# Transformer block with windowed attention and a ternary-weight feed-forward layer

A Trainium2 kernel in raw Bass, and a series of changes to it. Each change is traced through the code, then its result is given.

The kernel handles 8192 tokens in 16 chunks of 512. Each engine walks the same list of slots and runs every step whose slot formula matches, so normalisation and projections of one chunk, attention of another and the feed-forward part of a third are interleaved. Attention takes 256 score steps: the vector engine finds maxima and transposes, ScalarE takes exponentials, gpsimd splits the transposed probabilities into the high and low parts `th` and `tl`, and TensorE multiplies them with the values. The attention output `osum` is multiplied by inverse row sums in `o_norm` and split into `oT[0]` and `oT[1]`, where the last half of the last chunk uses ScalarE and the vector engine instead of gpsimd. Nothing orders the engines but semaphores, whose waits count increments by step number, with `USE` and `SPLIT` numbering the steps of the output and feed-forward stage.

## The inputs

The reference program's inputs, by name, type and shape:

~~~text
L0_attn_hidden: float32 [4, 2048, 256]
L0_attn_Wq: float32 [256, 256]
L0_attn_Wk: float32 [256, 256]
L0_attn_Wv: float32 [256, 256]
L0_attn_Wo: float32 [256, 256]
L0_ffn_W1: float32 [1024, 256]
L0_ffn_b1: float32 [1024]
L0_ffn_W2: float32 [256, 1024]
L0_ffn_b2: float32 [256]
~~~

## The kernel

This version passes the check below. Parts that the changes do not touch are left out, as marked.

~~~python
import concourse.bass as bass
from concourse import mybir
from contextlib import ExitStack
TOK, D, F = 8192, 256, 1024
CH = 512
NCH = TOK // CH
PER_BATCH = 2048 // CH
NQ = NCH * 16
NEG = -1e30
BIG = 61440.0
NX = 6
PARTS = ((0, 0), (1, 0), (0, 1))
WS = 256.0
V_LATE = 10
A_T, A_Q, A_K, A_V = (1, 2), (5, 14), (6, 15), (10, 13)
A_STATS, A_RSTD, A_NORM = (-24, -14), -12, (-7, -6)
N_STATS, N_RSTD, N_NORM = ((-14, 1, 11), (-13, 2, 17)), (-12, 3, 21), ((-5, 7, 23), (-3, 9, 22))
Q_DMA, K_DMA, V_DMA, A_CARRY = (7, 20), (15, 22), 17, 1
C_WO, C_STATS, C_RSTD = (8, 11), (10, 14), (12, 16)
C_T, C_F, C_Y = (12, 17), (14, 20), (18, 25)
E_WO, E_T = (C_WO[0], C_T[0]), (C_T[0], C_Y[0])
OUT_DMA, X_DMA = (23, 29), 36
X_LATE = (8, 17, 25)
PV_LAG, O_ADD, O_SPLIT = 8, 9, 15
R_INV, R_PARK, R_WIDEN, R_MUL = 9, 10, 11, 13
L_MAX, L_EXP, L_TURN, L_PART = 0, 1, 2, 3
E_VALUES, E_MUL, E_SPLIT = 0, 13, (19, 14)
NP = 3
V_CLEAR = (15, 18, 22, 26)
W_ABS, W_TERNARY, W_FOLD = (1, 2, 3, 4), (6, 8, 10, 12, 14, 16, 18, 20), (15, 16, 17, 18, 19, 20)
SLOTS = range(-44, NQ + 48)
def chunk_at(n, pos, first):
    c, r = divmod(n - pos, 16)
    c += first
    return c if r == 0 and 0 <= c < NCH else None
def stage_a(n, pos):
    return chunk_at(n, pos, 1)
def norm_at(n, pos, front):
    c = stage_a(n, pos)
    return 1 + front.index(n) if n in front else c if c == 0 or c and c > len(front) else None
def v_at(n, t):
    c = stage_a(n, A_V[t])
    return c if t else 1 if n == V_LATE else None if c == 1 else c
def spread(n, pos, soonest):
    c = stage_a(n, pos)
    return 0 if n == soonest - 16 else c or None
def stage_c(n, pos, end=None):
    c = chunk_at(n, pos, -1)
    if end in (None, pos):
        return c
    return NCH - 1 if chunk_at(n, end, -1) == NCH - 1 else None if c == NCH - 1 else c
def pair_at(n, lag):
    h, r = divmod(n - lag, 8)
    return divmod(h, 2) if r == 0 and 0 <= h < 2 * NCH else None
def group_at(n, lag):
    g, r = divmod(n - lag, 4)
    return g if r == 0 and 0 <= g < 4 * NCH else None
def split_at(n):
    if n == 16 * NCH - 16 + E_SPLIT[0]:
        return NCH - 1, 0
    if n == 16 * NCH - 8 + E_SPLIT[1]:
        return NCH - 1, 1
    ct = pair_at(n, O_SPLIT)
    return None if ct and ct[0] == NCH - 1 else ct
def mul_at(n):
    if n == 16 * NCH - 8 + E_MUL:
        return NCH - 1, 1
    ct = pair_at(n, R_MUL)
    return None if ct == (NCH - 1, 1) else ct
def values_at(n, lag):
    last = 4 * NCH - 1
    if n == 4 * last + lag - E_VALUES:
        return last
    gg = group_at(n, lag) or None
    return 0 if n == lag + 2 else None if gg == last else gg
def _turns():
    pos = {("C", "wo0"): C_WO[0], ("C", "wo1"): C_WO[1]}
    for h in range(2):
        pos["C", f"t{h}"] = C_T[h]
        pos["C", f"y{h}"] = C_Y[h]
        for f in range(4):
            pos["C", f"f{h}{f}"] = C_F[h] + f
    for i, p in enumerate((A_T[0], A_T[1], A_Q[0], A_K[0], A_V[0], A_V[1], A_Q[1], A_K[1])):
        pos["A", i] = p
    late = {("C", NCH - 1, "wo1"): E_WO[1] + 0.5, ("C", NCH - 1, "t1"): E_T[1] - 0.5}
    order = [(V_LATE if (stage, c, name) == ("A", 1, 4) else 16 * (c + (1 if stage == "C" else -1)) + late.get((stage, c, name), p), stage == "A", i, stage, c, name)
             for c in range(NCH) for i, ((stage, name), p) in enumerate(pos.items())]
    turn, holder, nxt = {}, {}, 0
    for slot, _, _, stage, c, name in sorted(order):
        nxt = nxt + 1 if slot >= W_FOLD[5] + 2 else (nxt + 1) % 2
        bank = 4 + nxt % 4
        if stage == "A" and c == 0 and 2 <= name < 6:
            bank = name - 2
        turn[stage, c, name] = bank, holder.get(bank)
        holder[bank] = stage, c, name
    names = [key[1:] for key in turn if key[0] == "C"]
    split = [key for key in names if key[1][0] in "tf"]
    return turn, {key: i for i, key in enumerate(names)}, {key: i for i, key in enumerate(split)}
TURN, USE, SPLIT = _turns()
def build(nc, x_d, wq_d, wk_d, wv_d, wo_d, w1_d, b1_d, w2_d, b2_d, identf_d, maskf_d, smask_d, kmask_d, out_d):
    f32, f16, b16 = mybir.dt.float32, mybir.dt.float16, mybir.dt.bfloat16
    ALU, ACT, AX = mybir.AluOpType, mybir.ActivationFunctionType, mybir.AxisListType
    x_t = x_d.rearrange("b s d -> (b s) d").rearrange("(c t p) d -> c p t d", p=128, t=4)
    out_t = out_d.rearrange("b s d -> (b s) d").rearrange("(c t p) d -> c p t d", p=128, t=4)
    with ExitStack() as ctx:
        def sb(name, shape, dt):
            return ctx.enter_context(nc.sbuf_tensor(name, shape, dt))
        def sem(name):
            return ctx.enter_context(nc.semaphore(name))
# ... lines 110 to 164 left out
        parked = [nc.dram_tensor(f"parked{t}", (2, 128, 32), f32, kind="Internal").ap() for t in range(2)]
        banks = [ctx.enter_context(nc.psum_tensor(f"ps{i}", [128, 512], f32)) for i in range(8)]
# ... lines 167 to 175 left out
        s_sc, s_pv, s_a, s_c = sem("s_sc"), sem("s_pv"), sem("s_a"), sem("s_c")
        s_wp, s_tp, s_gt, s_fp = sem("s_wp"), sem("s_tp"), sem("s_gt"), sem("s_fp")
        s_mx, s_rd, s_rt, s_on, s_tr = sem("s_mx"), sem("s_rd"), sem("s_rt"), sem("s_on"), sem("s_tr")
        s_alo, s_cdv, s_osum = sem("s_alo"), sem("s_cdv"), sem("s_osum")
        s_stA, s_agA, s_mvA, s_xnA = sem("s_stA"), sem("s_agA"), sem("s_mvA"), sem("s_xnA")
        s_stC, s_agC, s_mvC, s_xnC = sem("s_stC"), sem("s_agC"), sem("s_mvC"), sem("s_xnC")
        s_const, s_wlo, s_fc = sem("s_const"), sem("s_wlo"), sem("s_fc")
        s_xn0 = sem("s_xn0")
        s_gs, s_thr, s_tb, s_td = sem("s_gs"), sem("s_thr"), sem("s_tb"), sem("s_td")
        s_fe, s_ht = sem("s_fe"), sem("s_ht")
        s_ex, s_ahi, s_chi = sem("s_ex"), sem("s_ahi"), sem("s_chi")
        s_oc, s_whi, s_abs, s_mask = sem("s_oc"), sem("s_whi"), sem("s_abs"), sem("s_mask")
        s_lo, s_powA, s_rsA, s_powC, s_rsC = (
            sem("s_lo"), sem("s_powA"), sem("s_rsA"), sem("s_powC"), sem("s_rsC"))
        s_car, s_oh, s_ol, s_hp = sem("s_car"), sem("s_oh"), sem("s_ol"), sem("s_hp")
        d_s, d_km, s_zk, s_zm, s_kw = sem("d_s"), sem("d_km"), sem("s_zk"), sem("s_zm"), sem("s_kw")
        s_bz, s_bh, s_bias, s_zq, s_zv = sem("s_bz"), sem("s_bh"), sem("s_bias"), sem("s_zq"), sem("s_zv")
        nat = {n: xs[2 + i // 2][:, 2 * (i % 2):2 * (i % 2) + 2, :] for i, n in enumerate("qkvo")}
        n1, n2 = (vb[2][:, 2 * i:2 * i + 2].rearrange("p m a b c d e -> p (m a b c d e)").bitcast(f32) for i in range(2))
# ... lines 195 to 199 left out
        def by_four(bank):
            return bank[:, :].rearrange("p (b q) -> p q b", b=4)
        def a_bank(c, w):
            return banks[TURN["A", c, w - 8 * c][0]]
        def c_bank(c, name):
            return banks[TURN["C", c, name][0]]
# ... lines 206 to 240 left out
        NQD, NKD = (12, 8), (2, 1)
        block = ctx.enter_context(nc.Block())
        @block.sync
        def _(e):
            def place_v(c, m):
                b = c % 3
                e.wait_ge(s_alo, 8 * c + 6)
                e.wait_ge(s_zv, min(c, 2) + 1)
                if c >= 3:
                    e.wait_ge(s_pv, 4 * (c - 1))
                for h in range(4):
                    src = vd[32 * m:32 * m + 32, :, :, h].rearrange("p t v d g -> p (t v) (d g)")
                    dst = vb[b][32 * h:32 * h + 32, m, :, :, h].rearrange("p t v d g -> p (t v) (d g)")
                    e.dma_start(dst, src).then_inc(d_v[b], 16)
            e.dma_start(xs[0][:, 0:2, :], x_t[0][:, 0:2, :]).then_inc(d_x[0], 16)
            e.dma_start(identf[:, :], identf_d).then_inc(d_id, 16)
            e.dma_start(kmask, kmask_d).then_inc(d_km, 16)
            e.dma_start(smask, smask_d).then_inc(d_s, 16)
            for t in range(2):
                e.dma_start(nat["q"][:, t, :], wq_d[128 * t:128 * t + 128].rearrange("(g r) d -> r g d", g=2)
                            ).then_inc(d_w["q"], 16)
            for n, d in (("k", wk_d), ("v", wv_d)):
                e.dma_start(nat[n], d.rearrange("(t p) d -> p t d", p=128)).then_inc(d_w[n], 16)
            e.dma_start(pr[1][:, :], maskf_d).then_inc(d_m, 16)
            e.wait_ge(s_bz, 1)
            for r in (0, 32):
                e.dma_start(bt[0][r:r + 1, :], b1_d.rearrange("(a n) -> a n", a=1)).then_inc(d_b, 16)
                e.dma_start(bt[1][r:r + 1, :], b2_d.rearrange("(a n) -> a n", a=1)).then_inc(d_b, 16)
            e.dma_start(n1, w1_d.rearrange("(t p) d -> p t d", p=128)).then_inc(d_w["1"], 16)
            e.dma_start(n2, w2_d.rearrange("(t p) f -> p t f", p=128)).then_inc(d_w["2"], 16)
            for n in SLOTS:
                for t in range(2):
                    c = spread(n, Q_DMA[t], A_Q[t] + 2)
                    if c is not None:
                        place_q(e, c, t, ((0, 1, 2, 3), (0, 1, 2, 3), (0, 1, 2, 3) if c or t else (2, 3)))
                    c = spread(n, K_DMA[t], A_K[t] + 2)
                    if c is not None:
                        place_k(e, c, t, (0, 1) if c or t else (1,))
                c = spread(n, V_DMA, 17)
                if c is not None:
                    for m in range(4):
                        place_v(c, m)
        @block.gpsimd
        def _(e):
# ... lines 285 to 293 left out
            def mask_queries():
                e.wait_ge(d_s, 16)
                e.tensor_copy(qm[:, :, :, :, :].rearrange("p g a j b -> p (g a) (j b)").bitcast(f32),
                              pr[0][:, 0:256].unsqueeze(1).to_broadcast([128, 8, 256])).then_inc(s_zm, 1)
# ... lines 298 to 304 left out
            def clear_values(b, m):
                ins = e.memset(vb[b][:, m].rearrange("p a b c d e -> p (a b c d e)").bitcast(f32), 0.0)
                if m == 3:
                    ins.then_inc(s_zv, 1)
            def biases():
                e.wait_ge(d_b, 64)
                e.tensor_copy(bp[:, 0:F], bt[0][:, :])
                e.tensor_copy(bp[:, F:], bt[1][:, :]).then_inc(s_bh, 1)
            def rstd_a(c):
                m = c % 2
                e.wait_ge(s_mvA, c + 1)
                if c >= 2:
                    e.wait_ge(s_xnA, 2 * c - 2)
                e.tensor_tensor(rstdA[m][:, :], veA[:, :], mhalf[:, :], ALU.pow).then_inc(s_powA, 1)
                e.wait_ge(s_powA, c + 1)
                e.tensor_tensor(shiftA[m][:, :], meanA[:, :], rstdA[m][:, :], ALU.mult).then_inc(s_rsA, 1)
            def rstd_c(h):
                m = h % 2
                e.wait_ge(s_mvC, h + 1)
                if h >= 2:
                    e.wait_ge(s_xnC, h - 1)
                e.tensor_tensor(rstdC[m][:, :], veC[:, :], mhalf[:, 0:2], ALU.pow).then_inc(s_powC, 1)
                e.wait_ge(s_powC, h + 1)
                e.tensor_tensor(shiftC[m][:, :], meanC[:, :], rstdC[m][:, :], ALU.mult).then_inc(s_rsC, 1)
            def o_norm(c, t):
                e.wait_ge(d_r[t], 16 * (c + 1))
                e.wait_ge(s_osum, 4 * c + 2 * t + 2)
                e.tensor_tensor(osum[:, t, :], osum[:, t, :], rwide[t][:, :], ALU.mult).then_inc(s_on, 1)
            def o_split(c, t):
                e.wait_ge(s_on, 2 * c + t + 1)
                if c >= 1:
                    e.wait_ge(s_c, USE[c - 1, "wo1"] + 1)
                e.tensor_copy(oT[0][:, t, :], osum[:, t, :]).then_inc(s_oh, 1)
                e.wait_ge(s_oh, 2 * c + t + 1)
                e.tensor_tensor(oT[1][:, t, :], osum[:, t, :], oT[0][:, t, :], ALU.subtract).then_inc(s_ol, 1)
            def c_norm(c, u):
                h = 2 * c + u
                e.wait_ge(s_rsC, h + 1)
                if h >= 1:
                    e.wait_ge(s_c, USE[(h - 1) // 2, f"t{(h - 1) % 2}"] + 1)
                for t in range(2):
                    ins = e.tensor_scalar(xnC[:, t, 0:D - 1], xs[c % NX][:, 2 * u + t, 0:D - 1], rstdC[u][:, t:t + 1],
                                          shiftC[u][:, t:t + 1], ALU.mult, ALU.add)
                ins.then_inc(s_xnC, 1)
            def low(n):
                g = n // 4
                o = slice(384 * (n % 4), 384 * (n % 4) + 384)
                e.wait_ge(s_tr, n + 1)
                if g >= 2:
                    e.wait_ge(s_pv, g - 1)
                e.tensor_copy(th[g % 2][:, o], pt[n % 3][:, :]).then_inc(s_hp, 1)
                e.wait_ge(s_hp, n + 1)
                e.tensor_tensor(tl[g % 2][:, o], pt[n % 3][:, :], th[g % 2][:, o], ALU.subtract).then_inc(s_lo, 1)
            for n in SLOTS:
                if n == SLOTS[0]:
# ... lines 360 to 365 left out
                        clear_values(0, m)
                    biases()
                if n == -9:
                    for m in range(4):
                        clear_values(1, m)
                for h in range(2):
                    c = stage_c(n, C_RSTD[h])
                    if c is not None:
                        rstd_c(2 * c + h)
                        if (c, h) != (NCH - 1, 0):
                            c_norm(c, h)
                c = norm_at(n, A_RSTD, N_RSTD)
                if c is not None:
                    rstd_a(c)
                c = stage_a(n, A_CARRY)
                if c is not None and c >= 1:
                    carry(c)
                if n in V_CLEAR:
                    m = V_CLEAR.index(n)
                    e.wait_ge(s_td, 4 if m < 2 else 8)
                    clear_values(2, m)
                if 0 <= n - L_PART < NQ:
                    low(n - L_PART)
                ct = mul_at(n)
                if ct is not None and ct != (NCH - 1, 1):
                    o_norm(*ct)
                ct = split_at(n)
                if ct is not None and ct != (NCH - 1, 1):
                    o_split(*ct)
        @block.scalar
        def _(e):
            def park_r(c, t):
                e.wait_ge(s_rt, 2 * c + t + 1)
                if c >= 1:
                    e.wait_ge(d_r[t], 16 * c)
                e.dma_start(parked[t].rearrange("g p q -> p g q"), rturn[t][:, :, :]).then_inc(d_p[t], 16)
            def widen_r(c, t):
                e.wait_ge(d_p[t], 16 * (c + 1))
                if c >= 1:
                    e.wait_ge(s_on, 2 * (c - 1) + t + 1)
                e.dma_start(rwide[t][:, :], bass.AP(tensor=parked[t].tensor, offset=0, ap=[[1024, 8], [0, 16], [1, 512]])
                            ).then_inc(d_r[t], 16)
            def store(c, u):
                e.wait_ge(s_cdv, USE[c, f"y{u}"] + 1)
                e.dma_start(out_t[c][:, 2 * u:2 * u + 2, :], xs[c % NX][:, 2 * u:2 * u + 2, :]).then_inc(d_out[c % 2], 16)
            def load_x(c):
                e.dma_start(xs[c % NX][:, :, :], x_t[c]).then_inc(d_x[c % NX], 16)
            def mask_keys():
                e.wait_ge(d_km, 16)
                for g in range(2):
                    e.activation(kw[g][:, :, :], kmask.unsqueeze(1).to_broadcast([128, 16, 96]), ACT.Copy).then_inc(s_kw, 1)
            def masks():
                e.wait_ge(d_id, 16)
                e.activation(identb[:, :], identf[:, :], ACT.Copy)
                e.wait_ge(d_m, 16)
                e.activation(maskf[:, :], pr[1][:, :], ACT.Copy).then_inc(s_mask, 1)
            def weights(ws):
                for w in ws:
                    n, t = "qkvo"[w // 2], w % 2
                    e.wait_ge(s_wp, w + 1)
                    hi, src = wT[n][0][:, t, :], banks[4 + w % 4][:, 0:256]
                    if n == "v":
                        hi, src = hi.rearrange("p (a g) -> p g a", g=4), src.rearrange("p (g a) -> p g a", g=4)
                    e.activation(hi, src, ACT.Copy,
                                 scale=WS * (0.25 if n == "q" else 1.0)).then_inc(s_whi, 1)
            def magnitudes(j):
                e.wait_ge(d_w["1" if j < 2 else "2"], 16)
                if j == 0:
                    e.wait_ge(s_bias, 1)
                w = (n1 if j < 2 else n2).rearrange("p a b -> p (a b)")[:, 1024 * (j % 2):1024 * (j % 2) + 1024]
                e.activation(junk[j], w, ACT.Abs, accum_out=gpart[:, j // 2, j % 2:j % 2 + 1]).then_inc(s_abs, 1)
            def fold_w1(j):
                cols = slice(512 * (j % 2), 512 * (j % 2) + 512)
                dst = (w1T[:, 0, cols], w1L[:, cols], w1T[:, 1, cols])[j // 2]
                e.wait_ge(s_fp, j + 1)
                e.activation(dst, cbank[0][:, :], ACT.Copy).then_inc(s_fe, 1)
            def exps(n):
                p, m, bank = pr[n % NP], negm[n % 4], sbank[n % 3]
                r = rsum[n // 8 % 2][:, n // 4 % 2, n % 4, :]
                e.wait_ge(s_mx, n + 1)
                if n >= NP:
                    e.wait_ge(s_tr, n - NP + 1)
                if n >= 16:
                    e.wait_ge(s_rd, n // 8 - 1)
                for u in range(4):
                    ins = e.activation(p[:, 96 * u:96 * u + 96], bank[:, 96 * u:96 * u + 96], ACT.Exp,
                                       bias=m[:, u:u + 1], accum_out=r[:, u:u + 1])
                ins.then_inc(s_ex, 1)
# ... lines 454 to 461 left out
            def a_t(c, k):
                w = 8 * c + k
                e.wait_ge(s_a, w + 1)
                e.activation(xTA[0][:, k, :], a_bank(c, w)[:, :], ACT.Copy).then_inc(s_ahi, 1)
            def a_q(c, t):
                w = 8 * c + 2 + 4 * t
                e.wait_ge(s_a, w + 1)
                if c >= 1:
                    e.wait_ge(d_q[t], 16 * NQD[t] * c)
                e.activation(qst[t][:, 0, :].rearrange("p (q b) -> p q b", b=4), by_four(a_bank(c, w)), ACT.Copy, scale=1 / WS).then_inc(s_ahi, 1)
            def a_k(c, t):
                w = 8 * c + 3 + 4 * t
                e.wait_ge(s_a, w + 1)
                if c >= 2:
                    e.wait_ge(s_car, 2 * (c - 2) + t + 1)
                    for g in (2 * t, 2 * t + 1):
                        e.wait_ge(d_k[g], 16 * NKD[g // 2] * (c - 1))
                e.activation(kst[c % 2][t][:, 0, 64:], a_bank(c, w)[:, :], ACT.Copy, scale=1 / WS).then_inc(s_ahi, 1)
            def a_v(c, u):
                w = 8 * c + 4 + u
                e.wait_ge(s_a, w + 1)
                if c >= 1:
                    e.wait_ge(d_v[(c - 1) % 3], 256 * ((c - 1) // 3 + 1))
                e.activation(vd[:, 2 * u:2 * u + 2, 0].rearrange("p t h d g -> p t (h d g)"),
                             a_bank(c, w)[:, :].rearrange("p (a b) -> p a b", b=256), ACT.Copy, scale=1 / WS).then_inc(s_ahi, 1)
            def o_copy(gg):
                e.wait_ge(s_pv, gg + 1)
                e.activation(ohalf[:, :], pvbank[0:64, :], ACT.Copy).then_inc(s_oc, 1)
            def c_t(c, h):
                e.wait_ge(s_c, USE[c, f"t{h}"] + 1)
                e.activation(xTC[0][:, :, :].rearrange("p a b -> p (a b)"), c_bank(c, f"t{h}")[:, :],
                             ACT.Copy).then_inc(s_chi, 1)
            def c_f(c, h, f):
                e.wait_ge(s_c, USE[c, f"f{h}{f}"] + 1)
                e.activation(hT[0][:, 2 * f:2 * f + 2, :].rearrange("p a b -> p (a b)"), c_bank(c, f"f{h}{f}")[:, :],
                             ACT.Relu).then_inc(s_chi, 1)
            def o_high(c, t):
                e.wait_ge(s_on, 2 * c + t + 1)
                e.wait_ge(s_c, USE[c - 1, "wo1"] + 1)
                e.activation(oT[0][:, t, :], osum[:, t, :], ACT.Copy).then_inc(s_ht, 1)
            for n in SLOTS:
                if n == SLOTS[0]:
                    e.dma_start(xs[0][:, 2:4, :], x_t[0][:, 2:4, :]).then_inc(d_xb, 16)
                    load_x(1)
                    e.dma_start(nat["o"], wo_d.rearrange("(t p) d -> p t d", p=128)).then_inc(d_w["o"], 16)
                    mask_keys()
                if n == -16:
                    weights(range(6))
                    e.wait_ge(s_wlo, 4)
# ... lines 511 to 533 left out
                ct = pair_at(n, R_PARK)
                if ct is not None:
                    park_r(*ct)
                ct = pair_at(n, R_WIDEN)
                if ct is not None:
                    widen_r(*ct)
                gg = values_at(n, PV_LAG + 1)
                if gg is not None:
                    o_copy(gg)
                ct = split_at(n)
                if ct is not None and ct == (NCH - 1, 1):
                    o_high(*ct)
                for h in range(2):
                    c = stage_c(n, C_T[h] + 1, E_T[h] + 1)
                    if c is not None:
                        c_t(c, h)
                    for f in range(4):
                        c = stage_c(n, C_F[h] + f + 1)
                        if c is not None:
# ... lines 553 to 559 left out
                        a_q(c, t)
                    c = stage_a(n, A_K[t] + 1)
                    if c is not None:
                        a_k(c, t)
                    c = v_at(n - 1, t)
                    if c is not None:
                        a_v(c, t)
                if 0 <= n - L_EXP < NQ:
                    exps(n - L_EXP)
                for u in range(2):
                    c = norm_at(n, A_NORM[u], N_NORM[u])
                    if c is not None and (c, u) != (0, 1):
                        a_norm(c, u)
            e.wait_ge(d_out[0], 32 * NCH // 2)
            e.wait_ge(d_out[1], 32 * NCH // 2)
        @block.vector
        def _(e):
            def consts():
                e.memset(mhalf[:, :], -0.5).then_inc(s_const, 1)
# ... lines 579 to 584 left out
            def fold_consts():
# ... lines 586 to 591 left out
                e.memset(fold[3][:, :], 0.0)
                e.memset(xnC[:, :, D - 1:D], 1.0 + 2.0 ** -12).then_inc(s_fc, 1)
                e.wait_ge(s_fc, 1)
                e.memset(fold[2][0:1, 127:128], 1.0)
                e.memset(fold[3][32:33, 127:128], 4096.0).then_inc(s_fc, 1)
            def weights(ws):
                for w in ws:
                    n, t, bank = "qkvo"[w // 2], w % 2, banks[4 + w % 4]
                    hi, lo, src = wT[n][0][:, t, :], wT[n][1][:, t, :], bank[:, 0:256]
                    if n == "v":
                        hi, lo = (z.rearrange("p (a g) -> p g a", g=4) for z in (hi, lo))
                        src = src.rearrange("p (g a) -> p g a", g=4)
                    e.wait_ge(s_whi, w + 1)
                    e.scalar_tensor_tensor(out=lo, in0=src, scalar=WS * (0.25 if n == "q" else 1.0), in1=hi,
                                           op0=ALU.mult, op1=ALU.subtract).then_inc(s_wlo, 1)
            def bias_low():
                e.wait_ge(s_bh, 1)
                e.tensor_tensor(bp[32:64, 0:F], bt[0][32:64, :], bp[32:64, 0:F], ALU.subtract)
                e.tensor_tensor(bp[32:64, F:], bt[1][32:64, :], bp[32:64, F:], ALU.subtract).then_inc(s_bias, 1)
            def sums():
                e.wait_ge(s_abs, 4)
                e.tensor_reduce(gsum[:, :], gpart[:, :, :], AX.X, ALU.add).then_inc(s_gs, 1)
            def thresholds():
                e.wait_ge(s_gt, 1)
                e.tensor_scalar(thr[:, :], cbank[0][:, 0:2], 1.0 / (D * F), 1e-5, ALU.mult, ALU.add).then_inc(s_thr, 1)
                e.wait_ge(s_thr, 1)
                e.tensor_scalar(nthr[:, :], thr[:, :], -0.5, None, ALU.mult).then_inc(s_thr, 1)
                e.wait_ge(s_thr, 2)
                e.tensor_scalar(thr[:, :], thr[:, :], 0.5, None, ALU.mult).then_inc(s_thr, 1)
                e.wait_ge(s_thr, 3)
            def ternary(j):
# ... lines 623 to 632 left out
                e.scalar_tensor_tensor(out=dst, in0=bank[:, :], scalar=thr[:, k:k + 1], in1=below[:, :],
                                       op0=ALU.is_gt, op1=ALU.subtract).then_inc(s_td, 1)
            def biggest(n):
                e.wait_ge(s_sc, n + 1)
                if n >= 4:
                    e.wait_ge(s_ex, n - 3)
                e.tensor_reduce(negm[n % 4][:, :], sbank[n % 3][:, 0:384].rearrange("p (a b) -> p a b", b=96),
                                AX.X, ALU.max, negate=True).then_inc(s_mx, 1)
            def inverse(c, t):
                e.wait_ge(s_ex, 16 * c + 8 * t + 8)
                e.reciprocal(rden[t][:, :, 0:16], rsum[t][:, :, :, :].rearrange("p g i u -> p g (i u)")).then_inc(s_rd, 1)
            def turn_inverse(c, t):
                e.wait_ge(s_rd, 2 * c + t + 1)
                if c >= 1:
                    e.wait_ge(d_p[t], 16 * c)
                e.transpose(rturn[t][:, :, :].rearrange("p g q -> p (g q)"), rden[t][:, :, :].rearrange("p g q -> p (g q)")).then_inc(s_rt, 1)
            def turn(n):
                e.wait_ge(s_ex, n + 1)
                if n >= 3:
                    e.wait_ge(s_lo, n - 2)
                e.transpose(pt[n % 3][:, :], pr[n % NP][:, :]).then_inc(s_tr, 1)
            def first_norm():
                e.wait_ge(s_rsA, 1)
# ... lines 656 to 659 left out
            def a_stats(c, u):
                e.wait_ge(d_x[c % NX], 16 * (c // NX + 1))
                if c == 0 and u:
                    e.wait_ge(d_xb, 16)
                for t in (2 * u, 2 * u + 1):
                    e.bn_stats(stA[:, t, :], xs[c % NX][:, t, :]).then_inc(s_stA, 1)
            def a_aggr(c):
                e.wait_ge(s_stA, 4 * c + 4)
# ... lines 668 to 673 left out
                e.tensor_reduce(meanA[:, :], mvA[:, :, 0:1], AX.X, ALU.max, negate=True)
                e.tensor_reduce(veA[:, :], mvA[:, :, 1:3], AX.X, ALU.add).then_inc(s_mvA, 1)
            def a_t(c, k):
                w = 8 * c + k
                e.wait_ge(s_ahi, w + 1)
                e.tensor_tensor(xTA[1][:, k, :], a_bank(c, w)[:, :], xTA[0][:, k, :],
                                ALU.subtract).then_inc(s_alo, 1)
            def a_q(c, t):
                w = 8 * c + 2 + 4 * t
                e.wait_ge(s_ahi, w + 1)
                hi, lo = (qst[t][:, v, :].rearrange("p (q b) -> p q b", b=4) for v in range(2))
                e.scalar_tensor_tensor(out=lo, in0=by_four(a_bank(c, w)), scalar=1 / WS, in1=hi,
                                       op0=ALU.mult, op1=ALU.subtract).then_inc(s_alo, 1)
            def a_k(c, t):
                w = 8 * c + 3 + 4 * t
                hi, lo = (kst[c % 2][t][:, v, 64:] for v in range(2))
                e.wait_ge(s_ahi, w + 1)
                e.scalar_tensor_tensor(out=lo, in0=a_bank(c, w)[:, :], scalar=1 / WS, in1=hi,
                                       op0=ALU.mult, op1=ALU.subtract).then_inc(s_alo, 1)
            def a_v(c, u):
                w = 8 * c + 4 + u
                hi, lo = (vd[:, 2 * u:2 * u + 2, v].rearrange("p t h d g -> p t (h d g)") for v in range(2))
                e.wait_ge(s_ahi, w + 1)
                e.scalar_tensor_tensor(out=lo, in0=a_bank(c, w)[:, :].rearrange("p (a b) -> p a b", b=256),
                                       scalar=1 / WS, in1=hi, op0=ALU.mult, op1=ALU.subtract).then_inc(s_alo, 1)
            def o_add(gg):
                c, g = gg // 4, gg % 4
                e.wait_ge(s_oc, gg + 1)
                if c >= 1:
                    e.wait_ge(s_ol, 2 * (c - 1) + g // 2 + 1)
                e.tensor_tensor(osum[64 * (g % 2):64 * (g % 2) + 64, g // 2, :], pvbank[64:128, :], ohalf[:, :],
                                ALU.add).then_inc(s_osum, 1)
            def o_norm(c, t):
                e.wait_ge(d_r[t], 16 * (c + 1))
                e.wait_ge(s_osum, 4 * c + 2 * t + 2)
                e.tensor_tensor(osum[:, t, :], osum[:, t, :], rwide[t][:, :], ALU.mult).then_inc(s_on, 1)
            def o_low(c, t):
                e.wait_ge(s_ht, 1)
                e.tensor_tensor(oT[1][:, t, :], osum[:, t, :], oT[0][:, t, :], ALU.subtract).then_inc(s_ol, 1)
            def residual(c, u, name):
                x2 = xs[c % NX][:, 2 * u:2 * u + 2, :].rearrange("p a b -> p (a b)")
                e.wait_ge(s_c, USE[c, name] + 1)
                e.scalar_tensor_tensor(out=x2, in0=c_bank(c, name)[:, :], scalar=1 / WS if name[0] == "w" else 1.0,
                                       in1=x2, op0=ALU.mult, op1=ALU.add).then_inc(s_cdv, 1)
            def c_stats(c, u):
                h = 2 * c + u
                e.wait_ge(s_cdv, USE[c, f"wo{u}"] + 1)
                for t in range(2):
                    e.bn_stats(stC[:, t, :], xs[c % NX][:, 2 * u + t, :]).then_inc(s_stC, 1)
                e.wait_ge(s_stC, 2 * h + 2)
                if h >= 1:
                    e.wait_ge(s_rsC, h)
                for t in range(2):
                    ins = e.bn_aggr(mvC[:, t, 0:2], stC[:, t, :])
                ins.then_inc(s_agC, 1)
                e.wait_ge(s_agC, h + 1)
                e.tensor_reduce(meanC[:, :], mvC[:, :, 0:1], AX.X, ALU.max, negate=True)
                e.tensor_reduce(veC[:, :], mvC[:, :, 1:3], AX.X, ALU.add).then_inc(s_mvC, 1)
            def first_of_last():
                h = 2 * NCH - 2
                e.wait_ge(s_powC, h + 1)
                e.wait_ge(s_c, USE[NCH - 2, "t1"] + 1)
                for t in range(2):
                    ins = e.tensor_scalar(xnC[:, t, 0:D - 1], xs[(NCH - 1) % NX][:, t, 0:D - 1], meanC[:, t:t + 1],
                                          rstdC[0][:, t:t + 1], ALU.add, ALU.mult)
                ins.then_inc(s_xnC, 1)
            def c_t(c, h):
                e.wait_ge(s_chi, SPLIT[c, f"t{h}"] + 1)
                e.tensor_tensor(xTC[1][:, :, :].rearrange("p a b -> p (a b)"), c_bank(c, f"t{h}")[:, :],
                                xTC[0][:, :, :].rearrange("p a b -> p (a b)"),
                                ALU.subtract).then_inc(s_cdv, 1)
            def c_f(c, h, f):
                hi, lo = (hT[p][:, 2 * f:2 * f + 2, :].rearrange("p a b -> p (a b)") for p in range(2))
                e.wait_ge(s_chi, SPLIT[c, f"f{h}{f}"] + 1)
                e.scalar_tensor_tensor(out=lo, in0=c_bank(c, f"f{h}{f}")[:, :], scalar=0.0, in1=hi,
                                       op0=ALU.max, op1=ALU.subtract).then_inc(s_cdv, 1)
            for n in SLOTS:
                if n == SLOTS[0]:
# ... lines 752 to 766 left out
                if ct is not None:
                    inverse(*ct)
                if 0 <= n - L_TURN < NQ:
                    turn(n - L_TURN)
                if ct is not None:
                    turn_inverse(*ct)
                gg = values_at(n, O_ADD)
                if gg is not None:
                    o_add(gg)
                ct = mul_at(n)
                if ct is not None and ct == (NCH - 1, 1):
                    o_norm(*ct)
                ct = split_at(n)
                if ct is not None and ct == (NCH - 1, 1):
                    o_low(*ct)
                if 0 <= n - L_MAX < NQ:
                    biggest(n - L_MAX)
                for u in range(2):
                    c = stage_c(n, C_WO[u] + 1, E_WO[u] + 1)
                    if c is not None:
                        residual(c, u, f"wo{u}")
                    c = stage_c(n, C_T[u] + 1, E_T[u] + 1)
                    if c is not None:
                        c_t(c, u)
                    for f in range(4):
                        c = stage_c(n, C_F[u] + f + 1)
                        if c is not None:
                            c_f(c, u, f)
                    c = stage_c(n, C_Y[u] + 2)
                    if c is not None:
                        residual(c, u, f"y{u}")
# ... lines 798 to 812 left out
                for u in range(2):
                    c = norm_at(n, A_STATS[u], N_STATS[u])
                    if c is not None:
                        a_stats(c, u)
                        if u:
                            a_aggr(c)
                    c = stage_c(n, C_STATS[u])
                    if c is not None:
                        c_stats(c, u)
                        if (c, u) == (NCH - 1, 0):
                            first_of_last()
        @block.tensor
        def _(e):
            def weights(ws):
                for w in ws:
                    n, t, bank = "qkvo"[w // 2], w % 2, banks[4 + w % 4]
                    e.wait_ge(d_w[n], 32 if n == "q" else 16)
                    if w >= 4:
                        e.wait_ge(s_wlo, w - 3)
                    for c in range(2):
                        ins = e.transpose(bank[:, c * 128:(c + 1) * 128], nat[n][:, c, t * 128:(t + 1) * 128],
                                          identf[:, :])
                    ins.then_inc(s_wp, 1)
            def mean():
                e.wait_ge(s_gs, 1)
                e.matmul(cbank[0][:, 0:2], onesf[:, 0:128], gsum[:, :], start=True, stop=True).then_inc(s_gt, 1)
# ... lines 839 to 855 left out
            def fold_w1(j):
# ... lines 857 to 862 left out
                else:
                    e.wait_ge(s_fe, j)
                if j < 2:
                    e.matmul(bank[:, :], identh[:, :], w1T[:, 0, cols], start=True, stop=False)
# ... lines 867 to 891 left out
                    for m in range(2):
                        to = qm if g < 2 and m else qbd[g // 2]
                        keys = kw[g][:, blk, :] if g < 2 and m else ks[g][:, m, 32 * blk:32 * blk + 96]
                        ins = e.matmul(bank[:, 96 * u:96 * u + 96], to[:, g % 2, blk % 4, :, blk // 4], keys,
                                       start=(g < 2 and not first and m == 0 and u == 0),
                                       stop=(m == 1 and u == 3), skip_group_check=True)
                ins.then_inc(s_sc, 1)
            def values(gg):
                c, g = gg // 4, gg % 4
                e.wait_ge(s_lo, 4 * gg + 4)
                e.wait_ge(d_v[c % 3], 256 * (c // 3 + 1))
                if gg >= 1:
                    e.wait_ge(s_osum, gg)
                else:
                    e.wait_ge(s_alo, 6)
                k0 = 0 if c % PER_BATCH == 0 else -2
                for k in range(k0, 16):
                    i0, i1 = max(k, 0), min(k + 3, 16)
                    off, num = 64 * i0 + 32 * k + 64, i1 - i0
                    lhs = vb[(c if k >= 0 else c - 1) % 3][:, k % 4, k % 16 // 4, :, :, :, g].rearrange("p v h d -> p (v h d)")
                    for tt in (th, tl):
                        rhs = tt[gg % 2][:, off:off + 64 * num].rearrange("p (a b) -> p a b", b=64)[:, :, 0:32]
                        ins = e.matmul(pvbank[:, 32 * i0:32 * i1], lhs, rhs, start=(k == k0 and tt is th),
                                       stop=(k == 15), skip_group_check=True)
                ins.then_inc(s_pv, 1)
            def free(stage, c, name):
                bank, held = TURN[stage, c, name]
# ... lines 919 to 922 left out
                elif held is None:
                    e.wait_ge(s_fe, 6)
                    e.wait_ge(s_td, 8)
                elif held[0] == "A":
                    e.wait_ge(s_alo, 8 * held[1] + held[2] + 1)
                else:
                    e.wait_ge(s_cdv, USE[held[1:]] + 1)
                return banks[bank]
            def a_t(c, k):
# ... lines 932 to 951 left out
            def a_v(c, u):
                bank = free("A", c, 4 + u)
                for t in range(2):
                    m = 0
                    for wp, xp in PARTS:
                        for k in range(2):
                            ins = e.matmul(bank[:, t * 256:(t + 1) * 256],
                                           xTA[xp][:, k, (2 * u + t) * 128:(2 * u + t + 1) * 128],
                                           wT["v"][wp][:, k, :], start=(m == 0), stop=(m == 5))
                            m += 1
                ins.then_inc(s_a, 1)
            def wo(c, u):
# ... lines 964 to 966 left out
                for t in range(2):
                    m = 0
                    for wp, xp in PARTS:
                        for k in range(2):
# ... lines 971 to 973 left out
                            m += 1
                ins.then_inc(s_c, 1)
            def c_t(c, h):
                e.wait_ge(s_xnC, 2 * c + h + 1)
                bank = free("C", c, f"t{h}")
                for k in range(2):
                    for t in range(2):
                        at = (k * 2 + t) * 128
                        ins = e.transpose(bank[:, at:at + 128], xnC[:, t, k * 128:(k + 1) * 128], identf[:, :])
                ins.then_inc(s_c, 1)
            def c_f(c, h, f):
                bank = free("C", c, f"f{h}{f}")
                if c == 0:
                    e.wait_ge(s_fe, 6)
                e.wait_ge(s_chi, SPLIT[c, f"t{h}"] + 1)
                for j in range(2):
                    ff, o = slice((2 * f + j) * 128, (2 * f + j + 1) * 128), slice(j * 256, j * 256 + 256)
                    for xp in range(2):
                        if xp:
                            e.wait_ge(s_cdv, USE[c, f"t{h}"] + 1)
                        for k in range(2):
                            w = w1L[:, ff] if xp and k else w1T[:, k, ff]
                            ins = e.matmul(bank[:, o], w, xTC[xp][:, k, :], start=(xp + k == 0),
                                           stop=(xp + k == 2))
                ins.then_inc(s_c, 1)
            def c_y(c, h, t):
                bank = free("C", c, f"y{h}")
# ... lines 1001 to 1008 left out
                if t:
                    ins.then_inc(s_c, 1)
            def idle(count):
                for _ in range(count):
                    e.matmul(banks[3][:, 0:256], ones[:, 0:128], ones[:, :], start=True, stop=True)
# ... lines 1014 to 1064 left out
_INS = ["L0_attn_hidden", "L0_attn_Wq", "L0_attn_Wk", "L0_attn_Wv", "L0_attn_Wo",
# ... lines 1066 to 1082 left out
def kernel(**inputs):
# ... lines 1084 to 1088 left out
    for name, a in [(n, inputs[n]) for n in _INS] + list(_constants().items()):
        a = np.ascontiguousarray(a)
        arrays[f"in_{name}"] = a
        args.append(nc.dram_tensor(f"in_{name}", a.shape, mybir.dt.from_np(a.dtype), kind="ExternalInput").ap())
    out = nc.dram_tensor("out", (4, 2048, 256), mybir.dt.float32, kind="ExternalOutput").ap()
# ... lines 1094 to 1097 left out
~~~

## The check

Each version is built for the chip and then run in the instruction-level simulator with its race detector on. The run must end, and the outputs must be finite and agree with the reference within bounds. A version can fail by a data race (a PSUM bank conflict among them), a semaphore race, a deadlock, NaN or inf, wrong values, a read of memory that it has not written, or a refusal by the build. The simulator fills memory that was never written with NaN and refuses most reads of bytes that still belong to an earlier tile.

## Change 1, to the kernel above

~~~diff
--- before.py
+++ after.py
@@ -24,7 +24,8 @@
 PV_LAG, O_ADD, O_SPLIT = 8, 9, 15
 R_INV, R_PARK, R_WIDEN, R_MUL = 9, 10, 11, 13
 L_MAX, L_EXP, L_TURN, L_PART = 0, 1, 2, 3
-E_VALUES, E_MUL, E_SPLIT = 0, 13, (19, 14)
+N_LATE = 3
+E_VALUES, E_MUL, E_SPLIT = 2, 12, (18, 13)
 NP = 3
 V_CLEAR = (15, 18, 22, 26)
 W_ABS, W_TERNARY, W_FOLD = (1, 2, 3, 4), (6, 8, 10, 12, 14, 16, 18, 20), (15, 16, 17, 18, 19, 20)
@@ -182,7 +183,7 @@
         s_const, s_wlo, s_fc = sem("s_const"), sem("s_wlo"), sem("s_fc")
         s_xn0 = sem("s_xn0")
         s_gs, s_thr, s_tb, s_td = sem("s_gs"), sem("s_thr"), sem("s_tb"), sem("s_td")
-        s_fe, s_ht = sem("s_fe"), sem("s_ht")
+        s_fe, s_ht, s_lt = sem("s_fe"), sem("s_ht"), sem("s_lt")
         s_ex, s_ahi, s_chi = sem("s_ex"), sem("s_ahi"), sem("s_chi")
         s_oc, s_whi, s_abs, s_mask = sem("s_oc"), sem("s_whi"), sem("s_abs"), sem("s_mask")
         s_lo, s_powA, s_rsA, s_powC, s_rsC = (
@@ -372,8 +373,7 @@
                     c = stage_c(n, C_RSTD[h])
                     if c is not None:
                         rstd_c(2 * c + h)
-                        if (c, h) != (NCH - 1, 0):
-                            c_norm(c, h)
+                        c_norm(c, h)
                 c = norm_at(n, A_RSTD, N_RSTD)
                 if c is not None:
                     rstd_a(c)
@@ -384,7 +384,7 @@
                     m = V_CLEAR.index(n)
                     e.wait_ge(s_td, 4 if m < 2 else 8)
                     clear_values(2, m)
-                if 0 <= n - L_PART < NQ:
+                if 0 <= n - L_PART < NQ - N_LATE:
                     low(n - L_PART)
                 ct = mul_at(n)
                 if ct is not None and ct != (NCH - 1, 1):
@@ -495,10 +495,15 @@
                 e.wait_ge(s_c, USE[c, f"f{h}{f}"] + 1)
                 e.activation(hT[0][:, 2 * f:2 * f + 2, :].rearrange("p a b -> p (a b)"), c_bank(c, f"f{h}{f}")[:, :],
                              ACT.Relu).then_inc(s_chi, 1)
+            def late_high(n):
+                o = slice(384 * (n % 4), 384 * (n % 4) + 384)
+                e.wait_ge(s_tr, n + 1)
+                e.wait_ge(s_pv, n // 4 - 1)
+                e.activation(th[n // 4 % 2][:, o], pt[n % 3][:, :], ACT.Copy).then_inc(s_ht, 1)
             def o_high(c, t):
                 e.wait_ge(s_on, 2 * c + t + 1)
                 e.wait_ge(s_c, USE[c - 1, "wo1"] + 1)
-                e.activation(oT[0][:, t, :], osum[:, t, :], ACT.Copy).then_inc(s_ht, 1)
+                e.activation(oT[0][:, t, :], osum[:, t, :], ACT.Copy).then_inc(s_oh, 1)
             for n in SLOTS:
                 if n == SLOTS[0]:
                     e.dma_start(xs[0][:, 2:4, :], x_t[0][:, 2:4, :]).then_inc(d_xb, 16)
@@ -566,6 +571,8 @@
                         a_v(c, t)
                 if 0 <= n - L_EXP < NQ:
                     exps(n - L_EXP)
+                if NQ - N_LATE <= n - L_PART < NQ:
+                    late_high(n - L_PART)
                 for u in range(2):
                     c = norm_at(n, A_NORM[u], N_NORM[u])
                     if c is not None and (c, u) != (0, 1):
@@ -707,8 +714,12 @@
                 e.wait_ge(d_r[t], 16 * (c + 1))
                 e.wait_ge(s_osum, 4 * c + 2 * t + 2)
                 e.tensor_tensor(osum[:, t, :], osum[:, t, :], rwide[t][:, :], ALU.mult).then_inc(s_on, 1)
+            def late_low(n):
+                o = slice(384 * (n % 4), 384 * (n % 4) + 384)
+                e.wait_ge(s_ht, n - NQ + N_LATE + 1)
+                e.tensor_tensor(tl[n // 4 % 2][:, o], pt[n % 3][:, :], th[n // 4 % 2][:, o], ALU.subtract).then_inc(s_lt, 1)
             def o_low(c, t):
-                e.wait_ge(s_ht, 1)
+                e.wait_ge(s_oh, 2 * c + t + 1)
                 e.tensor_tensor(oT[1][:, t, :], osum[:, t, :], oT[0][:, t, :], ALU.subtract).then_inc(s_ol, 1)
             def residual(c, u, name):
                 x2 = xs[c % NX][:, 2 * u:2 * u + 2, :].rearrange("p a b -> p (a b)")
@@ -729,14 +740,6 @@
                 e.wait_ge(s_agC, h + 1)
                 e.tensor_reduce(meanC[:, :], mvC[:, :, 0:1], AX.X, ALU.max, negate=True)
                 e.tensor_reduce(veC[:, :], mvC[:, :, 1:3], AX.X, ALU.add).then_inc(s_mvC, 1)
-            def first_of_last():
-                h = 2 * NCH - 2
-                e.wait_ge(s_powC, h + 1)
-                e.wait_ge(s_c, USE[NCH - 2, "t1"] + 1)
-                for t in range(2):
-                    ins = e.tensor_scalar(xnC[:, t, 0:D - 1], xs[(NCH - 1) % NX][:, t, 0:D - 1], meanC[:, t:t + 1],
-                                          rstdC[0][:, t:t + 1], ALU.add, ALU.mult)
-                ins.then_inc(s_xnC, 1)
             def c_t(c, h):
                 e.wait_ge(s_chi, SPLIT[c, f"t{h}"] + 1)
                 e.tensor_tensor(xTC[1][:, :, :].rearrange("p a b -> p (a b)"), c_bank(c, f"t{h}")[:, :],
@@ -781,6 +784,8 @@
                     o_low(*ct)
                 if 0 <= n - L_MAX < NQ:
                     biggest(n - L_MAX)
+                if NQ - N_LATE <= n - L_PART < NQ:
+                    late_low(n - L_PART)
                 for u in range(2):
                     c = stage_c(n, C_WO[u] + 1, E_WO[u] + 1)
                     if c is not None:
@@ -819,8 +824,6 @@
                     c = stage_c(n, C_STATS[u])
                     if c is not None:
                         c_stats(c, u)
-                        if (c, u) == (NCH - 1, 0):
-                            first_of_last()
         @block.tensor
         def _(e):
             def weights(ws):
@@ -898,7 +901,9 @@
                 ins.then_inc(s_sc, 1)
             def values(gg):
                 c, g = gg // 4, gg % 4
-                e.wait_ge(s_lo, 4 * gg + 4)
+                e.wait_ge(s_lo, min(4 * gg + 4, NQ - N_LATE))
+                if 4 * gg + 4 == NQ:
+                    e.wait_ge(s_lt, N_LATE)
                 e.wait_ge(d_v[c % 3], 256 * (c // 3 + 1))
                 if gg >= 1:
                     e.wait_ge(s_osum, gg)
~~~

The change moves the last three `low` steps to `late_high` and `late_low`, returns the last chunk's first `c_norm` to gpsimd, shifts the final slots, and has `o_high` increment `s_oh`. Two things are to be checked: whether every wait on `s_lo` in `turn` and `values` stays reachable, and whether gpsimd's last `s_oh` increment and wait in `o_split` are ordered before `o_high`'s increment.

`low` now runs for steps 0 to 252, so `s_lo` ends at 253. `turn(255)` waits for `n - 2`, which is 253. `values(62)` waits for 252, and `values(63)` for `min(256, 253)` and for `s_lt` at 3, which the three `late_low` steps supply. All these waits are reachable.

With `E_SPLIT` at (18, 13), gpsimd runs `o_split(15, 0)` in slot 258: its `tensor_copy` takes `s_oh` to 31, and `e.wait_ge(s_oh, 2 * c + t + 1)` waits for 31 before the subtraction. ScalarE runs `o_high(15, 1)` in slot 261 and adds to the same `s_oh`, after waiting for `s_on` at 32 and for chunk 14's `wo1`.

Gpsimd's last share of `s_on` is `o_norm(15, 0)` in slot 253, before the split, and its last `low` is in slot 255. After the split it does nothing until slot 268. So no wait of `o_high` covers the copy. If `o_high` finishes first, it takes `s_oh` from 30 to 31 and meets gpsimd's wait without the copy: a semaphore race.

Verdict: it fails with a semaphore race.

Result: the version failed with a semaphore race.

~~~text
SemaphoreRace: Activation (I-6228) increments semaphore 179:s_oh from 31 to 32 and is not ordered after Pool (I-3149)'s wait for it >= 31, which can be met by Pool (I-3147) (incremented it to 31) and also by this update: on hardware the wait may pass after either.
~~~

## Change 2, to the kernel above

~~~diff
--- before.py
+++ after.py
@@ -773,19 +773,13 @@
                 gg = values_at(n, O_ADD)
                 if gg is not None:
                     o_add(gg)
-                ct = mul_at(n)
-                if ct is not None and ct == (NCH - 1, 1):
-                    o_norm(*ct)
-                ct = split_at(n)
-                if ct is not None and ct == (NCH - 1, 1):
-                    o_low(*ct)
                 if 0 <= n - L_MAX < NQ:
                     biggest(n - L_MAX)
                 for u in range(2):
-                    c = stage_c(n, C_WO[u] + 1, E_WO[u] + 1)
+                    c = stage_c(n, C_WO[u] + 1)
                     if c is not None:
                         residual(c, u, f"wo{u}")
-                    c = stage_c(n, C_T[u] + 1, E_T[u] + 1)
+                    c = stage_c(n, C_T[u] + 1)
                     if c is not None:
                         c_t(c, u)
                     for f in range(4):
~~~

The change deletes the vector engine's calls of `o_norm` and `o_low` for the last chunk and drops the `E_WO` and `E_T` slots from its `residual` and `c_t` calls. Two things are to be checked: whether `s_on` and `s_ol` still reach every value waited for, and whether the vector engine increments `s_cdv` in the order that `USE` numbers the last chunk's steps.

There are 32 pairs of chunk and half. Gpsimd calls `o_norm` and `o_split` only for `ct != (NCH - 1, 1)`, which is 31 pairs, so it takes `s_on` and `s_ol` to 31. The deleted vector calls held the 32nd increment of each: `o_norm(15, 1)` for `s_on` and `o_low(15, 1)` for `s_ol`. ScalarE still calls `o_high(15, 1)` in slot 262, and its `e.wait_ge(s_on, 2 * c + t + 1)` asks for 32. That value never comes, nor does `s_ol` at 32, so the second half of the last `oT[1]` is never signalled.

On `s_cdv`, the vector engine now runs chunk 15's `residual` for `wo1` in slot 268 and `c_t` for `t0` in slot 269, while `USE` numbers `t0` (12) before `wo1` (12.5). The `c_f` wait meant for `t0` could be met by `wo1`. This second fault is not reached: `c_f` first needs `s_chi` from ScalarE's `c_t(15, 0)` in slot 269, and ScalarE is parked in slot 262. The run deadlocks.

Verdict: it deadlocks.

Result: the version deadlocked.

~~~text
DeadlockException: Deadlock detected!
simulate(): machine quiescent with 46 timeline(s) still parked — deadlock:
  core 0 I-19829: parked on DeviceAcquire { device: Engine { engine: PE, component: WAIT_STAGE }, role: OTHER, parts: DeviceParts { mask: 65535, mode: 0 } }
  core 0 I-19829: parked on SemWait { wait: SyncWait { sync_type: semaphore, id: 179, ant_name: Some("s_ol"), wait_mode: sem_ge_imm, wait_value: Some(32), wait_reg: None }, receive_overhead_ns: 29 }
  core 0 I-19830: parked on DeviceAcquire { device: Engine { engine: PE, component: WAIT_STAGE }, role: OTHER, parts: DeviceParts { mask: 65535, mode: 0 } }
  core 0 I-19831: parked on DeviceAcquire { device: Engine { engine: PE, component: WAIT_STAGE }, role: OTHER, parts: DeviceParts { mask: 65535, mode: 0 } }
[cut]
~~~

## Change 3, to the kernel above

~~~diff
--- before.py
+++ after.py
@@ -24,7 +24,8 @@
 PV_LAG, O_ADD, O_SPLIT = 8, 9, 15
 R_INV, R_PARK, R_WIDEN, R_MUL = 9, 10, 11, 13
 L_MAX, L_EXP, L_TURN, L_PART = 0, 1, 2, 3
-E_VALUES, E_MUL, E_SPLIT = 0, 13, (19, 14)
+N_LATE = 3
+E_VALUES, E_MUL, E_SPLIT = 2, 12, (18, 13)
 NP = 3
 V_CLEAR = (15, 18, 22, 26)
 W_ABS, W_TERNARY, W_FOLD = (1, 2, 3, 4), (6, 8, 10, 12, 14, 16, 18, 20), (15, 16, 17, 18, 19, 20)
@@ -182,7 +183,7 @@
         s_const, s_wlo, s_fc = sem("s_const"), sem("s_wlo"), sem("s_fc")
         s_xn0 = sem("s_xn0")
         s_gs, s_thr, s_tb, s_td = sem("s_gs"), sem("s_thr"), sem("s_tb"), sem("s_td")
-        s_fe, s_ht = sem("s_fe"), sem("s_ht")
+        s_fe, s_ht, s_lt = sem("s_fe"), sem("s_ht"), sem("s_lt")
         s_ex, s_ahi, s_chi = sem("s_ex"), sem("s_ahi"), sem("s_chi")
         s_oc, s_whi, s_abs, s_mask = sem("s_oc"), sem("s_whi"), sem("s_abs"), sem("s_mask")
         s_lo, s_powA, s_rsA, s_powC, s_rsC = (
@@ -372,8 +373,7 @@
                     c = stage_c(n, C_RSTD[h])
                     if c is not None:
                         rstd_c(2 * c + h)
-                        if (c, h) != (NCH - 1, 0):
-                            c_norm(c, h)
+                        c_norm(c, h)
                 c = norm_at(n, A_RSTD, N_RSTD)
                 if c is not None:
                     rstd_a(c)
@@ -384,7 +384,7 @@
                     m = V_CLEAR.index(n)
                     e.wait_ge(s_td, 4 if m < 2 else 8)
                     clear_values(2, m)
-                if 0 <= n - L_PART < NQ:
+                if 0 <= n - L_PART < NQ - N_LATE:
                     low(n - L_PART)
                 ct = mul_at(n)
                 if ct is not None and ct != (NCH - 1, 1):
@@ -495,6 +495,11 @@
                 e.wait_ge(s_c, USE[c, f"f{h}{f}"] + 1)
                 e.activation(hT[0][:, 2 * f:2 * f + 2, :].rearrange("p a b -> p (a b)"), c_bank(c, f"f{h}{f}")[:, :],
                              ACT.Relu).then_inc(s_chi, 1)
+            def late_high(n):
+                o = slice(384 * (n % 4), 384 * (n % 4) + 384)
+                e.wait_ge(s_tr, n + 1)
+                e.wait_ge(s_pv, n // 4 - 1)
+                e.activation(th[n // 4 % 2][:, o], pt[n % 3][:, :], ACT.Copy).then_inc(s_ht, 1)
             def o_high(c, t):
                 e.wait_ge(s_on, 2 * c + t + 1)
                 e.wait_ge(s_c, USE[c - 1, "wo1"] + 1)
@@ -566,6 +571,8 @@
                         a_v(c, t)
                 if 0 <= n - L_EXP < NQ:
                     exps(n - L_EXP)
+                if NQ - N_LATE <= n - L_PART < NQ:
+                    late_high(n - L_PART)
                 for u in range(2):
                     c = norm_at(n, A_NORM[u], N_NORM[u])
                     if c is not None and (c, u) != (0, 1):
@@ -707,8 +714,12 @@
                 e.wait_ge(d_r[t], 16 * (c + 1))
                 e.wait_ge(s_osum, 4 * c + 2 * t + 2)
                 e.tensor_tensor(osum[:, t, :], osum[:, t, :], rwide[t][:, :], ALU.mult).then_inc(s_on, 1)
+            def late_low(n):
+                o = slice(384 * (n % 4), 384 * (n % 4) + 384)
+                e.wait_ge(s_ht, n - NQ + N_LATE + 1)
+                e.tensor_tensor(tl[n // 4 % 2][:, o], pt[n % 3][:, :], th[n // 4 % 2][:, o], ALU.subtract).then_inc(s_lt, 1)
             def o_low(c, t):
-                e.wait_ge(s_ht, 1)
+                e.wait_ge(s_ht, N_LATE + 1)
                 e.tensor_tensor(oT[1][:, t, :], osum[:, t, :], oT[0][:, t, :], ALU.subtract).then_inc(s_ol, 1)
             def residual(c, u, name):
                 x2 = xs[c % NX][:, 2 * u:2 * u + 2, :].rearrange("p a b -> p (a b)")
@@ -729,14 +740,6 @@
                 e.wait_ge(s_agC, h + 1)
                 e.tensor_reduce(meanC[:, :], mvC[:, :, 0:1], AX.X, ALU.max, negate=True)
                 e.tensor_reduce(veC[:, :], mvC[:, :, 1:3], AX.X, ALU.add).then_inc(s_mvC, 1)
-            def first_of_last():
-                h = 2 * NCH - 2
-                e.wait_ge(s_powC, h + 1)
-                e.wait_ge(s_c, USE[NCH - 2, "t1"] + 1)
-                for t in range(2):
-                    ins = e.tensor_scalar(xnC[:, t, 0:D - 1], xs[(NCH - 1) % NX][:, t, 0:D - 1], meanC[:, t:t + 1],
-                                          rstdC[0][:, t:t + 1], ALU.add, ALU.mult)
-                ins.then_inc(s_xnC, 1)
             def c_t(c, h):
                 e.wait_ge(s_chi, SPLIT[c, f"t{h}"] + 1)
                 e.tensor_tensor(xTC[1][:, :, :].rearrange("p a b -> p (a b)"), c_bank(c, f"t{h}")[:, :],
@@ -781,6 +784,8 @@
                     o_low(*ct)
                 if 0 <= n - L_MAX < NQ:
                     biggest(n - L_MAX)
+                if NQ - N_LATE <= n - L_PART < NQ:
+                    late_low(n - L_PART)
                 for u in range(2):
                     c = stage_c(n, C_WO[u] + 1, E_WO[u] + 1)
                     if c is not None:
@@ -819,8 +824,6 @@
                     c = stage_c(n, C_STATS[u])
                     if c is not None:
                         c_stats(c, u)
-                        if (c, u) == (NCH - 1, 0):
-                            first_of_last()
         @block.tensor
         def _(e):
             def weights(ws):
@@ -898,7 +901,9 @@
                 ins.then_inc(s_sc, 1)
             def values(gg):
                 c, g = gg // 4, gg % 4
-                e.wait_ge(s_lo, 4 * gg + 4)
+                e.wait_ge(s_lo, min(4 * gg + 4, NQ - N_LATE))
+                if 4 * gg + 4 == NQ:
+                    e.wait_ge(s_lt, N_LATE)
                 e.wait_ge(d_v[c % 3], 256 * (c // 3 + 1))
                 if gg >= 1:
                     e.wait_ge(s_osum, gg)
~~~

The change moves the last three `low` steps to `late_high` and `late_low`, returns the last chunk's first `c_norm` to gpsimd, shifts the final slots, and raises `o_low`'s wait on `s_ht`. Two things are to be checked: whether `s_ht` counts three `late_high` steps before `o_high`, and whether `turn` and `values` wait for every access to `pt`, `th` and `tl` that they depend on.

`late_high` runs on ScalarE in slots 256, 257 and 258 for steps 253, 254 and 255, and `o_high(15, 1)` follows in slot 261. These four are the only increments of `s_ht`, all on one engine, and the Trainium skill's PSUM page calls ScalarE's queue strict FIFO. So `late_low` waits for 1, 2 and 3, and `o_low`'s `N_LATE + 1`, which is 4, can be met only when `o_high` has written `oT[0]`.

`turn(255)` overwrites `pt[0]`, last read by `low(252)`; it waits for `s_lo` at 253, exactly the count gpsimd still gives. Steps 253 to 255 read `pt[1]`, `pt[2]` and `pt[0]`, and no `turn` follows to overwrite them. `late_high` writes `th[1]` after `s_pv` reaches 62, so `values(61)`, its previous reader, is done; `late_low` inherits that wait through `s_ht` before writing `tl[1]`.

`values(63)` waits for `s_lo` at 253, covering `low(252)`, and for `s_lt` at 3. Each `late_low` ran after its `late_high`, so `th` and `tl` are both complete.

Verdict: it passes the check.

Result: the version passed the check.

## Change 4, on top of change 3

~~~diff
--- before.py
+++ after.py
@@ -719,7 +719,7 @@
                 e.wait_ge(s_ht, n - NQ + N_LATE + 1)
                 e.tensor_tensor(tl[n // 4 % 2][:, o], pt[n % 3][:, :], th[n // 4 % 2][:, o], ALU.subtract).then_inc(s_lt, 1)
             def o_low(c, t):
-                e.wait_ge(s_ht, N_LATE + 1)
+                e.wait_ge(s_oh, 2 * c + t + 1)
                 e.tensor_tensor(oT[1][:, t, :], osum[:, t, :], oT[0][:, t, :], ALU.subtract).then_inc(s_ol, 1)
             def residual(c, u, name):
                 x2 = xs[c % NX][:, 2 * u:2 * u + 2, :].rearrange("p a b -> p (a b)")
~~~

The change makes `o_low` wait on `s_oh` for `2 * c + t + 1` instead of on `s_ht` for `N_LATE + 1`. Two things are to be checked: whether the increments of `s_oh` reach the value that `o_low` waits for, and whether that wait orders `o_low`'s read of `oT[0]` after the write in `o_high`.

`s_oh` is incremented in one function, `o_split`, by `e.tensor_copy(oT[0][:, t, :], osum[:, t, :]).then_inc(s_oh, 1)`. Gpsimd calls it for every pair of chunk and half except (15, 1): 32 pairs less one, so the count ends at 31. `o_low` is called only for (15, 1), where `2 * c + t + 1` is 32. The 32nd increment does not exist.

The write that `o_low` needs is the `e.activation` of `o_high(15, 1)`, and in the version it starts from that instruction increments `s_ht`, as its fourth increment. It adds nothing to `s_oh`, so the new wait neither is met by that write nor orders the read after it.

The vector engine reaches `o_low` in slot 261 and stays there. Behind it in program order lie chunk 14's `c_f` steps for `f10` to `f13`, its `residual` for `y1` and chunk 15's `residual`, `c_t` and `c_f` steps, which increment `s_cdv`. ScalarE's `store(14, 1)` waits on `s_cdv` for `y1`, so `d_out` never reaches its final count. The kernel deadlocks.

Verdict: it deadlocks.

Result: the version deadlocked.

~~~text
DeadlockException: Deadlock detected!
simulate(): machine quiescent with 13 timeline(s) still parked — deadlock:
  Core 0: DVE is stuck at I-9446 (TensorTensor, kernel.py:723): s_oh (Sem179) is 31 and must be >= 32. Everything found on this core that adds to it has run; PL I-3147 (TensorCopy, kernel.py:338) is the last in program order.
  Core 0: ACT is stuck at I-6240 (DMACopy, kernel.py:410): s_cdv (Sem145) is 205 and must be >= 211. DVE I-9448 (TensorScalarPtr, kernel.py:751) would add 1, but comes 1 instruction after I-9446, where DVE is stuck; 18 more instructions would add to it.
  Core 0: PE is stuck at I-19834 (EventSemaphore, just before kernel.py:976): s_cdv (Sem145) is 205 and must be >= 206. DVE
~~~

## Change 5, on top of change 3

~~~diff
--- before.py
+++ after.py
@@ -25,7 +25,6 @@
 R_INV, R_PARK, R_WIDEN, R_MUL = 9, 10, 11, 13
 L_MAX, L_EXP, L_TURN, L_PART = 0, 1, 2, 3
 N_LATE = 3
-E_VALUES, E_MUL, E_SPLIT = 2, 12, (18, 13)
 NP = 3
 V_CLEAR = (15, 18, 22, 26)
 W_ABS, W_TERNARY, W_FOLD = (1, 2, 3, 4), (6, 8, 10, 12, 14, 16, 18, 20), (15, 16, 17, 18, 19, 20)
@@ -56,24 +55,8 @@
 def group_at(n, lag):
     g, r = divmod(n - lag, 4)
     return g if r == 0 and 0 <= g < 4 * NCH else None
-def split_at(n):
-    if n == 16 * NCH - 16 + E_SPLIT[0]:
-        return NCH - 1, 0
-    if n == 16 * NCH - 8 + E_SPLIT[1]:
-        return NCH - 1, 1
-    ct = pair_at(n, O_SPLIT)
-    return None if ct and ct[0] == NCH - 1 else ct
-def mul_at(n):
-    if n == 16 * NCH - 8 + E_MUL:
-        return NCH - 1, 1
-    ct = pair_at(n, R_MUL)
-    return None if ct == (NCH - 1, 1) else ct
 def values_at(n, lag):
-    last = 4 * NCH - 1
-    if n == 4 * last + lag - E_VALUES:
-        return last
-    gg = group_at(n, lag) or None
-    return 0 if n == lag + 2 else None if gg == last else gg
+    return 0 if n == lag + 2 else group_at(n, lag) or None
 def _turns():
     pos = {("C", "wo0"): C_WO[0], ("C", "wo1"): C_WO[1]}
     for h in range(2):
@@ -386,10 +369,10 @@
                     clear_values(2, m)
                 if 0 <= n - L_PART < NQ - N_LATE:
                     low(n - L_PART)
-                ct = mul_at(n)
+                ct = pair_at(n, R_MUL)
                 if ct is not None and ct != (NCH - 1, 1):
                     o_norm(*ct)
-                ct = split_at(n)
+                ct = pair_at(n, O_SPLIT)
                 if ct is not None and ct != (NCH - 1, 1):
                     o_split(*ct)
         @block.scalar
@@ -503,7 +486,7 @@
             def o_high(c, t):
                 e.wait_ge(s_on, 2 * c + t + 1)
                 e.wait_ge(s_c, USE[c - 1, "wo1"] + 1)
-                e.activation(oT[0][:, t, :], osum[:, t, :], ACT.Copy).then_inc(s_ht, 1)
+                e.activation(oT[0][:, t, :], osum[:, t, :], ACT.Copy).then_inc(s_oh, 1)
             for n in SLOTS:
                 if n == SLOTS[0]:
                     e.dma_start(xs[0][:, 2:4, :], x_t[0][:, 2:4, :]).then_inc(d_xb, 16)
@@ -545,7 +528,7 @@
                 gg = values_at(n, PV_LAG + 1)
                 if gg is not None:
                     o_copy(gg)
-                ct = split_at(n)
+                ct = pair_at(n, O_SPLIT)
                 if ct is not None and ct == (NCH - 1, 1):
                     o_high(*ct)
                 for h in range(2):
@@ -719,7 +702,7 @@
                 e.wait_ge(s_ht, n - NQ + N_LATE + 1)
                 e.tensor_tensor(tl[n // 4 % 2][:, o], pt[n % 3][:, :], th[n // 4 % 2][:, o], ALU.subtract).then_inc(s_lt, 1)
             def o_low(c, t):
-                e.wait_ge(s_ht, N_LATE + 1)
+                e.wait_ge(s_oh, 2 * c + t + 1)
                 e.tensor_tensor(oT[1][:, t, :], osum[:, t, :], oT[0][:, t, :], ALU.subtract).then_inc(s_ol, 1)
             def residual(c, u, name):
                 x2 = xs[c % NX][:, 2 * u:2 * u + 2, :].rearrange("p a b -> p (a b)")
@@ -776,10 +759,10 @@
                 gg = values_at(n, O_ADD)
                 if gg is not None:
                     o_add(gg)
-                ct = mul_at(n)
+                ct = pair_at(n, R_MUL)
                 if ct is not None and ct == (NCH - 1, 1):
                     o_norm(*ct)
-                ct = split_at(n)
+                ct = pair_at(n, O_SPLIT)
                 if ct is not None and ct == (NCH - 1, 1):
                     o_low(*ct)
                 if 0 <= n - L_MAX < NQ:
~~~

The change removes the special end slots, so the last chunk's values, multiplications and splits follow the regular schedule, and `o_high` and `o_low` signal through `s_oh`. Two things are to be checked: whether the waits leading to `o_high` place its `s_oh` increment after gpsimd's last one in `o_split`, and whether the last `o_add`, `o_norm`, `o_high` and `o_low` run in dependency order.

`pair_at(n, O_SPLIT)` puts gpsimd's `o_split(15, 0)` in slot 255; it takes `s_oh` to 31 and waits for 31. Gpsimd's next work is `rstd_c(29)` and `c_norm(14, 1)` in slot 256, which takes `s_xnC` to 30. TensorE's `c_t(14, 1)` waits for `s_xnC` at 30 and then gives the `s_c` increment that `USE` numbers `t1` of chunk 14. ScalarE's `c_t(14, 1)` waits for that in slot 258, and `o_high(15, 1)` follows on the same engine in slot 263. Its increment of `s_oh` is therefore always the 32nd, made after gpsimd's wait has passed.

The last group, 63, reaches `o_copy` and `o_add` in slot 261, and `pair_at(n, R_MUL)` gives `o_norm(15, 1)` the same slot. The vector engine's loop calls `o_add` first, so `s_osum` reaches the 64 that `o_norm` waits for. `o_high` waits for `s_on` at 32, which counts that `o_norm`. `o_low`, in slot 263, waits for `s_oh` at 32, which needs all 31 gpsimd copies and `o_high`. Each step follows its producer.

Verdict: it passes the check.

Result: the version passed the check.

## Change 6, on top of change 3

~~~diff
--- before.py
+++ after.py
@@ -25,7 +25,7 @@
 R_INV, R_PARK, R_WIDEN, R_MUL = 9, 10, 11, 13
 L_MAX, L_EXP, L_TURN, L_PART = 0, 1, 2, 3
 N_LATE = 3
-E_VALUES, E_MUL, E_SPLIT = 2, 12, (18, 13)
+E_VALUES, E_MUL, E_SPLIT = 0, 13, (18, 14)
 NP = 3
 V_CLEAR = (15, 18, 22, 26)
 W_ABS, W_TERNARY, W_FOLD = (1, 2, 3, 4), (6, 8, 10, 12, 14, 16, 18, 20), (15, 16, 17, 18, 19, 20)
~~~

The change sets `E_VALUES`, `E_MUL` and `E_SPLIT` so that the last group's values come two slots later and the last multiplication and second split one slot later. Two things are to be checked: whether the vector engine reaches the last `o_add` before the `o_norm` that waits on its `s_osum`, and whether gpsimd's last `s_on` increment is ordered before the vector engine's.

With `E_VALUES` at 0, `values_at(n, O_ADD)` yields group 63 in slot 252 + 9, which is 261. With `E_MUL` at 13, `mul_at` yields (15, 1) in slot 248 + 13, also 261. Within a slot the vector engine's loop calls `o_add` before `o_norm`, so `s_osum` reaches 64 from the instruction ahead, and `o_norm` waits for 64. `o_add(63)` needs `s_oc` at 64, from ScalarE's `o_copy` in slot 261, ahead of `o_high` in slot 262. The wait cannot block itself.

Gpsimd runs `o_norm(15, 0)` in slot 253, taking `s_on` to 31, and `low(252)` in slot 255, taking `s_lo` to 253. The Trainium skill's GPSIMD Engine Reference says a core starts an instruction after its share of the one before, and that completion needs all eight cores; so `s_lo` at 253 implies that the multiplication is done.

The vector engine's `turn(255)` waits for `s_lo` at 253 in slot 257, before its `o_norm(15, 1)` in slot 261. Its increment is always the 32nd, and `o_split(15, 0)`'s wait for 31 has one source.

Verdict: it passes the check.

Result: the version passed the check.
